# Reordering of the softmax transposes, their evacuation and the last exp of each token group in `assign`, on ScalarE and TensorE

A Trainium2 kernel in raw Bass, reviewed for correctness before it was run.

## The reference

~~~python
import numpy as np
import jax
import jax.numpy as jnp
def _softmax(x, axis=-1):
    return jax.nn.softmax(x, axis=axis)
def _gelu(x):
    return jax.nn.gelu(x, approximate=True)
def _silu(x):
    return jax.nn.silu(x)
def _sigmoid(x):
    return jax.nn.sigmoid(x)
def _layernorm(x, axis=-1, eps=1e-5):
    m = jnp.mean(x, axis=axis, keepdims=True)
    v = jnp.var(x, axis=axis, keepdims=True)
    return (x - m) / jnp.sqrt(v + eps)
def _scatter_add(tgt, idx, src, axis=0):
    return tgt.at[idx].add(src)
def _segment_sum(src, seg, n):
    return jax.ops.segment_sum(src, seg, n)
kernel_name = 'mk_conv_preact_d2_conv_nchw512_1294a0'
def setup_inputs(seed: int = 0):
    np.random.seed(seed)
    _w = jnp.asarray
    def _rec_inputs():
        import jax
        import jax.numpy as jnp
        _gk = jax.random.key(seed)
        x = -0.0002928 + 1 * jax.random.normal(jax.random.fold_in(_gk, 1), (2, 512, 64, 64), jnp.float32)
        return x
    x = _rec_inputs()
    def _L0_conv_setup():
        import jax, jax.numpy as jnp
        import numpy as np
        DIM = 512
        D_STATE = 16
        D_CONV = 4
        D_INNER = 1024
        DT_RANK = 32
        EPS = 1e-05
        def _selective_scan(u, delta, A, Bm, Cm, D_skip):
            def step(h, inp):
                u_t, d_t, b_t, c_t = inp
                dA = jnp.exp(d_t[..., None] * A)
                dBu = (d_t * u_t)[..., None] * b_t[:, None, :]
                h = dA * h + dBu
                y = jnp.einsum('bdn,bn->bd', h, c_t)
                return (h, y)
            B, L, d = u.shape
            h0 = jnp.zeros((B, d, A.shape[1]), u.dtype)
            xs = (u.transpose(1, 0, 2), delta.transpose(1, 0, 2), Bm.transpose(1, 0, 2), Cm.transpose(1, 0, 2))
            _, ys = jax.lax.scan(step, h0, xs)
            y = ys.transpose(1, 0, 2)
            return y + u * D_skip
        def _mamba_layer(x, ln_w, ln_b, in_proj_w, conv_w, conv_b, x_proj_w, dt_proj_w, dt_proj_b, A_log, D_skip, out_proj_w):
            B, C = x.shape[:2]
            img_dims = x.shape[2:]
            xf = x.reshape(B, C, -1).transpose(0, 2, 1)
            mu = jnp.mean(xf, -1, keepdims=True)
            var = jnp.mean(jnp.square(xf - mu), -1, keepdims=True)
            xn = (xf - mu) * jax.lax.rsqrt(var + EPS) * ln_w + ln_b
            xz = xn @ in_proj_w.T
            xin, z = jnp.split(xz, 2, axis=-1)
            xc = xin.transpose(0, 2, 1)
            w = conv_w[:, None, :]
            xc = jax.lax.conv_general_dilated(xc, w, window_strides=(1,), padding=[(D_CONV - 1, 0)], feature_group_count=D_INNER, dimension_numbers=('NCH', 'OIH', 'NCH'))
            xc = jax.nn.silu(xc + conv_b[None, :, None])
            xs = xc.transpose(0, 2, 1)
            x_dbl = xs @ x_proj_w.T
            dt = x_dbl[..., :DT_RANK]
            Bm = x_dbl[..., DT_RANK:DT_RANK + D_STATE]
            Cm = x_dbl[..., DT_RANK + D_STATE:]
            delta = jax.nn.softplus(dt @ dt_proj_w.T + dt_proj_b)
            A = -jnp.exp(A_log)
            y = _selective_scan(xs, delta, A, Bm, Cm, D_skip)
            y = y * jax.nn.silu(z)
            out = y @ out_proj_w.T
            return out.transpose(0, 2, 1).reshape(B, C, *img_dims)
        key = jax.random.key(seed)
        ks = jax.random.split(key, 8)
        s = 0.02
        x = jax.random.normal(ks[0], (2, DIM, 64, 64), jnp.float32)
        in_proj_w = jax.random.normal(ks[1], (2 * D_INNER, DIM), jnp.float32) * s
        conv_w = jax.random.normal(ks[2], (D_INNER, D_CONV), jnp.float32) * 0.25
        conv_b = jnp.zeros((D_INNER,), jnp.float32)
        x_proj_w = jax.random.normal(ks[3], (DT_RANK + 2 * D_STATE, D_INNER), jnp.float32) * s
        dt_proj_w = jax.random.normal(ks[4], (D_INNER, DT_RANK), jnp.float32) * DT_RANK ** (-0.5)
        dt_proj_b = jnp.full((D_INNER,), -4.0, jnp.float32)
        A_log = jnp.log(jnp.broadcast_to(jnp.arange(1, D_STATE + 1, dtype=jnp.float32), (D_INNER, D_STATE)))
        D_skip = jnp.ones((D_INNER,), jnp.float32)
        out_proj_w = jax.random.normal(ks[5], (DIM, D_INNER), jnp.float32) * s
        ln_w = jnp.ones((DIM,), jnp.float32)
        ln_b = jnp.zeros((DIM,), jnp.float32)
        return {'x': x, 'ln_w': ln_w, 'ln_b': ln_b, 'in_proj_w': in_proj_w, 'conv_w': conv_w, 'conv_b': conv_b, 'x_proj_w': x_proj_w, 'dt_proj_w': dt_proj_w, 'dt_proj_b': dt_proj_b, 'A_log': A_log, 'D_skip': D_skip, 'out_proj_w': out_proj_w}
    _L0_conv_all = _L0_conv_setup()
    _L0_conv_in = {k: v for k, v in _L0_conv_all.items() if k in ('ln_w', 'ln_b', 'in_proj_w', 'conv_w', 'conv_b', 'x_proj_w', 'dt_proj_w', 'dt_proj_b', 'A_log', 'D_skip', 'out_proj_w', )}
    del _L0_conv_all
    def _L1_conv_setup():
        import jax, jax.numpy as jnp
        import numpy as np
        MOVING_AVG_RATE = 0.999
        EPS_NORM = 1e-12
        EPS_MEAN = 1e-06
        def _l2norm(a):
            n = jnp.linalg.norm(a, axis=1, keepdims=True)
            return a / jnp.maximum(n, EPS_NORM)
        key = jax.random.key(seed)
        k1, k2 = jax.random.split(key)
        x = jax.random.normal(k1, (8, 512, 64, 64), dtype=jnp.float32)
        m = jax.random.normal(k2, (1024, 512), dtype=jnp.float32)
        return {'x': x, 'm': m}
    _L1_conv_all = _L1_conv_setup()
    _L1_conv_in = {k: v for k, v in _L1_conv_all.items() if k in ('m', )}
    del _L1_conv_all
    return {
        "x": x,
        "L0_conv_ln_w": _L0_conv_in["ln_w"],
        "L0_conv_ln_b": _L0_conv_in["ln_b"],
        "L0_conv_in_proj_w": _L0_conv_in["in_proj_w"],
        "L0_conv_conv_w": _L0_conv_in["conv_w"],
        "L0_conv_conv_b": _L0_conv_in["conv_b"],
        "L0_conv_x_proj_w": _L0_conv_in["x_proj_w"],
        "L0_conv_dt_proj_w": _L0_conv_in["dt_proj_w"],
        "L0_conv_dt_proj_b": _L0_conv_in["dt_proj_b"],
        "L0_conv_A_log": _L0_conv_in["A_log"],
        "L0_conv_D_skip": _L0_conv_in["D_skip"],
        "L0_conv_out_proj_w": _L0_conv_in["out_proj_w"],
        "L1_conv_m": _L1_conv_in["m"],
    }
def reference(x, L0_conv_ln_w, L0_conv_ln_b, L0_conv_in_proj_w, L0_conv_conv_w, L0_conv_conv_b, L0_conv_x_proj_w, L0_conv_dt_proj_w, L0_conv_dt_proj_b, L0_conv_A_log, L0_conv_D_skip, L0_conv_out_proj_w, L1_conv_m):
    import jax
    import jax.numpy as jnp
    def _L0_conv_ref(x, ln_w, ln_b, in_proj_w, conv_w, conv_b, x_proj_w, dt_proj_w, dt_proj_b, A_log, D_skip, out_proj_w):
        import jax, jax.numpy as jnp
        import numpy as np
        DIM = 512
        D_STATE = 16
        D_CONV = 4
        D_INNER = 1024
        DT_RANK = 32
        EPS = 1e-05
        def _selective_scan(u, delta, A, Bm, Cm, D_skip):
            def step(h, inp):
                u_t, d_t, b_t, c_t = inp
                dA = jnp.exp(d_t[..., None] * A)
                dBu = (d_t * u_t)[..., None] * b_t[:, None, :]
                h = dA * h + dBu
                y = jnp.einsum('bdn,bn->bd', h, c_t)
                return (h, y)
            B, L, d = u.shape
            h0 = jnp.zeros((B, d, A.shape[1]), u.dtype)
            xs = (u.transpose(1, 0, 2), delta.transpose(1, 0, 2), Bm.transpose(1, 0, 2), Cm.transpose(1, 0, 2))
            _, ys = jax.lax.scan(step, h0, xs)
            y = ys.transpose(1, 0, 2)
            return y + u * D_skip
        def _mamba_layer(x, ln_w, ln_b, in_proj_w, conv_w, conv_b, x_proj_w, dt_proj_w, dt_proj_b, A_log, D_skip, out_proj_w):
            B, C = x.shape[:2]
            img_dims = x.shape[2:]
            xf = x.reshape(B, C, -1).transpose(0, 2, 1)
            mu = jnp.mean(xf, -1, keepdims=True)
            var = jnp.mean(jnp.square(xf - mu), -1, keepdims=True)
            xn = (xf - mu) * jax.lax.rsqrt(var + EPS) * ln_w + ln_b
            xz = xn @ in_proj_w.T
            xin, z = jnp.split(xz, 2, axis=-1)
            xc = xin.transpose(0, 2, 1)
            w = conv_w[:, None, :]
            xc = jax.lax.conv_general_dilated(xc, w, window_strides=(1,), padding=[(D_CONV - 1, 0)], feature_group_count=D_INNER, dimension_numbers=('NCH', 'OIH', 'NCH'))
            xc = jax.nn.silu(xc + conv_b[None, :, None])
            xs = xc.transpose(0, 2, 1)
            x_dbl = xs @ x_proj_w.T
            dt = x_dbl[..., :DT_RANK]
            Bm = x_dbl[..., DT_RANK:DT_RANK + D_STATE]
            Cm = x_dbl[..., DT_RANK + D_STATE:]
            delta = jax.nn.softplus(dt @ dt_proj_w.T + dt_proj_b)
            A = -jnp.exp(A_log)
            y = _selective_scan(xs, delta, A, Bm, Cm, D_skip)
            y = y * jax.nn.silu(z)
            out = y @ out_proj_w.T
            return out.transpose(0, 2, 1).reshape(B, C, *img_dims)
        return _mamba_layer(x, ln_w, ln_b, in_proj_w, conv_w, conv_b, x_proj_w, dt_proj_w, dt_proj_b, A_log, D_skip, out_proj_w)
    def _L1_conv_ref(x, m):
        import jax, jax.numpy as jnp
        import numpy as np
        MOVING_AVG_RATE = 0.999
        EPS_NORM = 1e-12
        EPS_MEAN = 1e-06
        def _l2norm(a):
            n = jnp.linalg.norm(a, axis=1, keepdims=True)
            return a / jnp.maximum(n, EPS_NORM)
        b, c, h, w = x.shape
        k = m.shape[0]
        xf = jnp.transpose(x, (0, 2, 3, 1)).reshape(-1, c)
        xn = _l2norm(xf)
        mn = _l2norm(m)
        score = xn @ mn.T
        idx = jnp.argmax(score, axis=1)
        counts = jax.ops.segment_sum(jnp.ones(xf.shape[0], dtype=xf.dtype), idx, num_segments=k)
        esum = jax.ops.segment_sum(xf, idx, num_segments=k)
        emean = esum / (counts[:, None] + EPS_MEAN)
        new_m = m * MOVING_AVG_RATE + emean * (1.0 - MOVING_AVG_RATE)
        soft = jax.nn.softmax(score, axis=1)
        out = soft @ new_m
        return jnp.transpose(out.reshape(b, h, w, c), (0, 3, 1, 2))
    def _gn(v, G=32, eps=1e-5):
        B_, C_, H_, W_ = v.shape
        g = v.reshape(B_, G, C_ // G, H_, W_)
        m = jnp.mean(g, axis=(2, 3, 4), keepdims=True)
        s = jnp.var(g, axis=(2, 3, 4), keepdims=True)
        return ((g - m) / jnp.sqrt(s + eps)).reshape(v.shape)
    def _ln_c(v, eps=1e-6):
        m = jnp.mean(v, axis=1, keepdims=True)
        s = jnp.var(v, axis=1, keepdims=True)
        return (v - m) / jnp.sqrt(s + eps)
    def _ln_t(v, eps=1e-5):
        m = jnp.mean(v, axis=-1, keepdims=True)
        s = jnp.var(v, axis=-1, keepdims=True)
        return (v - m) / jnp.sqrt(s + eps)
    def _to_tokens(v):
        B_, C_, H_, W_ = v.shape
        return v.reshape(B_, C_, H_ * W_).transpose(0, 2, 1)
    def _from_tokens(t, like):
        B_, C_, H_, W_ = like.shape
        return t.transpose(0, 2, 1).reshape(B_, C_, H_, W_)
    x = x + _L0_conv_ref(_gn(x), L0_conv_ln_w, L0_conv_ln_b, L0_conv_in_proj_w, L0_conv_conv_w, L0_conv_conv_b, L0_conv_x_proj_w, L0_conv_dt_proj_w, L0_conv_dt_proj_b, L0_conv_A_log, L0_conv_D_skip, L0_conv_out_proj_w)
    x = x + _L1_conv_ref(_gn(x), L1_conv_m)
    return x
_drawn_inputs = setup_inputs
def setup_inputs(seed=0):
    import zlib
    import numpy as np
    out = dict(_drawn_inputs(seed))
    spreads = {'L0_conv_ln_w': (1.0, 0.6),
     'L0_conv_ln_b': (0.0, 0.8),
     'L0_conv_conv_b': (0.0, 0.8),
     'L0_conv_dt_proj_b': (-4.0, 0.6),
     'L0_conv_D_skip': (1.0, 0.6)}
    factors = {'L0_conv_conv_w': 2.739,
     'L0_conv_x_proj_w': 8.0,
     'L0_conv_dt_proj_w': 8.0,
     'L0_conv_A_log': 8.0}
    for name, (base, spread) in spreads.items():
        noise = np.random.default_rng([zlib.crc32(name.encode()), seed]).standard_normal(out[name].shape)
        drawn = base * np.exp(spread * noise) if base else spread * noise
        out[name] = jnp.asarray(drawn.astype(out[name].dtype))
    for name, factor in factors.items():
        out[name] = (out[name] * factor).astype(out[name].dtype)
    return out
~~~

## The kernel before

This version passed the check below.

Parts that the change does not touch are left out, as marked.

~~~python
from contextlib import ExitStack
import concourse.bass as bass
from concourse import mybir
F32 = mybir.dt.float32
F32R = mybir.dt.float32r
ALU = mybir.AluOpType
ACT = mybir.ActivationFunctionType
AXX = mybir.AxisListType.X
P = 128
NB = 2
L = 64 * 64
T = 512
NJ = L // T
NG = NB * NJ
DIM = 512
KC = DIM // P
DI = 1024
KD = DI // P
NS = 16
RANK = 32
TAPS = 4
HIST = TAPS - 1
KM = 1024
KK = KM // P
GN_EPS = 1e-5
LN_EPS = 1e-5
NORM_EPS = 1e-12
MEAN_EPS = 1e-6
RATE = 0.999
DELTA, DU, U, Z = range(4)
class Place:
    def __init__(self, nc, ctx, tag):
        self.nc, self.ctx, self.tag = nc, ctx, tag
    def sb(self, name, shape, dt=F32):
        return self.ctx.enter_context(self.nc.sbuf_tensor(f"{self.tag}_{name}", shape, dt))
    def ps(self, name, shape, dt=F32):
        return self.ctx.enter_context(self.nc.psum_tensor(f"{self.tag}_{name}", shape, dt))
    def sem(self, name):
        return self.ctx.enter_context(self.nc.semaphore(f"{self.tag}_{name}"))
# ... lines 40 to 167 left out
def front(nc, keep, d):
    RING = 5
# ... lines 170 to 178 left out
    SEQ = [what for g in range(NG + 1) for what in blocks(g)]
    AT = {what: i for i, what in enumerate(SEQ)}
# ... lines 181 to 672 left out
def scan(nc, keep, d):
    HALF = P // 2
    PAIRS = 8
    SCANS = 2 * PAIRS
    ALL = KD * PAIRS
    BLOCKS = NG * KD
    SLOT = [n % 3 for n in range(ALL - 1)] + [1]
    PAST = [ALL - 4 - ALL, ALL - 1 - ALL, ALL - 2 - ALL] + [n - 3 for n in range(3, ALL - 1)] + [ALL - 3]
    NDIAG = 4 * NS
    AHEAD = 3
    DIAGS = (1, 1, 1, 2, 2, 1, 1, 0)
    with ExitStack() as ctx:
# ... lines 685 to 765 left out
        with ExitStack() as steps:
# ... lines 767 to 863 left out
            def _(act):
# ... lines 865 to 875 left out
                def make_diag(g, u, e):
# ... lines 877 to 879 left out
                    nc.scalar.activation(diag[:, u, n, k, :], fold[:], ACT.Copy, scale=b_col[:, k, n:n + 1]).then_inc(s_diag, 1)
                def write_skip(g, i, turned):
                    if turned:
                        act.wait_ge(s_dut, KD * g + i + 2)
                    else:
# ... lines 885 to 1071 left out
        HALVES = [(c, f) for c in range(KC) for f in range(KM // T)]
        PER = T // P
# ... lines 1074 to 1117 left out
            def _(pe):
                def turn_m(n):
                    c, f = HALVES[n]
                    if n >= 4:
                        pe.wait_ge(s_lo, n - 3)
                    for i in range(PER):
                        last = nc.tensor.transpose(tr[:, n % 4, i * P:(i + 1) * P], mn[:, f * PER + i, c * P:(c + 1) * P],
                                                   keep.ident[:])
                    last.then_inc(s_tr, 1)
                def project_last(m):
                    if m >= 2:
                        pe.wait_ge(s_o, KC * (NG - 1) + m - 1)
                    for i in range(KD):
                        done = nc.tensor.matmul(last_ps[:, m % 2, :], w_out[:, i, m * P:(m + 1) * P], yg[:, 1, i, :],
                                                start=(i == 0), stop=(i == KD - 1))
                    done.then_inc(s_op, 1)
                for m in range(3):
                    project_last(m)
                pe.wait_ge(s_mn, KK)
                for n in range(4):
                    turn_m(n)
                project_last(3)
                for n in range(4, 8):
                    turn_m(n)
            @block.vector
            def _(dve):
                def low(n):
                    c, f = HALVES[n]
                    cols = slice(f * T, (f + 1) * T)
                    dve.wait_ge(s_hi, n + 1)
                    nc.vector.tensor_tensor(keep.mt[1][:, c, cols], tr[:, n % 4, :], keep.mt[0][:, c, cols].bitcast(F32),
                                            ALU.subtract).then_inc(s_lo, 1)
                statistics(dve, NB - 1, NJ - 2, KC - 1)
                dve.wait_ge(s_root, 1)
                nc.vector.tensor_scalar(norm[:], norm[:], NORM_EPS, None, ALU.max).then_inc(step, 1)
                dve.wait_ge(step, 1)
                nc.vector.reciprocal(norm[:], norm[:]).then_inc(step, 1)
                dve.wait_ge(step, 2)
                for k in range(KK):
                    nc.vector.tensor_scalar(mn[:, k, :], keep.m[:, k, :], norm[:, k:k + 1], None, ALU.mult).then_inc(s_mn, 1)
                for m in range(3):
                    statistics(dve, NB - 1, NJ - 1, m)
                for n in range(4):
                    low(n)
                statistics(dve, NB - 1, NJ - 1, 3)
                for n in range(4, 8):
                    low(n)
                dve.wait_ge(s_res, KC * NG)
                dve.wait_ge(s_lo, 8)
                dve.wait_ge(keep.iota_loaded, 16)
def assign(nc, keep, d):
    SUMS = (0, 2, 4, 6, KK)
    TT = T // P
    with ExitStack() as ctx:
        w = Place(nc, ctx, "as")
        v = keep.v
        vp = [w.sb("v_hi", [P, KC, T], F32R), w.sb("v_lo", [P, KC, T], F32R)]
        xt = [w.sb("xt_hi", [P, 2, TT, DIM], F32R), w.sb("xt_lo", [P, 2, TT, DIM], F32R)]
        sq = w.sb("sq", [P, DIM])
        ss = w.sb("ss", [P, TT])
        nrm = w.sb("nrm", [P, TT])
        rn = w.sb("rn", [P, TT])
        top = w.sb("top", [P, TT, 8])
        nb = w.sb("nb", [P, TT])
        near = w.sb("near", [P, TT, 8])
        oh = w.sb("oh", [P, 2, TT, KM], F32R)
        e = keep.e
        es = w.sb("es", [P, TT])
        er = w.sb("er", [P, TT])
        et = keep.et
        sc_ps = w.ps("sc_ps", [P, 2, KM])
        tr_ps = w.ps("tr_ps", [P, 2, T])
        sum_ps = w.ps("sum_ps", [P, 2, T])
        share = w.sb("share", [P, KK])
        ones = w.sb("ones", [P, 1])
        s_step = w.sem("new_m_step")
        s_cnt = w.sem("counts_done")
        s_x = keep.x_loaded
        s_v = w.sem("v_done")
        s_vh = w.sem("v_hi_done")
        s_vl = w.sem("v_lo_done")
        s_vt = w.sem("tokens_transposed")
        s_tt = w.sem("softmax_transposed")
        s_xh = w.sem("xt_hi_done")
        s_ss = w.sem("squares")
        s_xl = w.sem("xt_lo_done")
        s_nr = w.sem("norm_done")
        s_cl = w.sem("norm_clamped")
        s_rn = w.sem("rn_done")
        s_sc = w.sem("scored")
        s_top = w.sem("top_done")
        s_nb = w.sem("bias_done")
        s_ix = w.sem("index_done")
        s_if = w.sem("index_float")
        s_oh = w.sem("onehot_done")
        s_ex = w.sem("exp_done")
        s_er = w.sem("exp_sum_inverted")
        s_en = w.sem("softmax_done")
        s_et = w.sem("softmax_turned")
        s_sp = w.sem("sums_done")
        s_ad = w.sem("sums_added")
        s_ct = w.sem("counted")
        s_zc = w.sem("count_zeroed")
        s_zs = w.sem("sums_zeroed")
        st_e = [w.sem(f"softmax_stored{i}") for i in range(2)]
        block = ctx.enter_context(nc.Block())
        def chunks(eng, main):
            def pair(b, i, fixed):
                for u in range(2):
                    g = b * NJ + 2 * i + u
                    if fixed:
                        main(g, u, g // 2, lambda n: (g + n) // NJ if g + n < NG else None, g == 0)
                    else:
                        main(g, u, b * (NJ // 2) + i, lambda n: b, False)
            for b in range(NB):
                head = 1 if b == 0 else 0
                for i in range(head):
                    pair(b, i, True)
                for i in range(head, NJ // 2 - 1):
                    pair(b, i, False)
                pair(b, NJ // 2 - 1, True)
        @block.sync
        def _(sp):
            def load(g):
                sp.wait_ge(s_vl, g + 1)
                sp.wait_ge(s_vt, TT * g + TT)
                sp.dma_start(v[:], d.x1[g]).then_inc(s_x, 16)
            def store(g, u):
                sp.wait_ge(s_et, 2 * TT * g + 4 * TT)
                sp.dma_start(d.soft[g], et[:, u]).then_inc(st_e[u], 16)
            def main(g, u, i, after, first):
                if after(1) is not None:
                    load(g + 1)
                if not first:
                    store(g - 1, 1 - u)
            for u in range(2):
                sp.sem_inc(st_e[u], 16)
            chunks(sp, main)
            sp.wait_ge(st_e[0], 16 * NG // 2 + 16)
            sp.dma_start(et[:, 0], d.soft[0]).then_inc(keep.e_loaded, 16)
            store(NG - 1, 1)
            sp.wait_ge(st_e[1], 16 * NG // 2 + 16)
        @block.gpsimd
        def _(pool):
            nc.gpsimd.memset(keep.count[:], 0.0).then_inc(s_zc, 1)
            pool.wait_ge(s_zc, 1)
            def main(g, u, i, after, first):
                for s in range(TT):
                    n = TT * g + s
                    pool.wait_ge(s_oh, n + 3)
                    pool.wait_ge(s_ct, n + TT + 1)
                    nc.gpsimd.tensor_tensor(keep.count[:], keep.count[:], oh[:, u, s, :].bitcast(F32),
                                            ALU.add).then_inc(s_ct, 1)
            pool.sem_inc(s_ct, TT + 1)
            chunks(pool, main)
            pool.wait_ge(s_ct, TT * NG + TT + 1)
        @block.scalar
        def _(act):
            def norm_v(b, g):
                act.wait_ge(s_x, 16 * g + 16)
                for k in range(KC):
                    c = b * KC + k
                    last = nc.scalar.activation(v[:, k, :], v[:, k, :], ACT.Identity,
                                                bias=keep.shift[:, c:c + 1], scale=keep.scale[:, c:c + 1])
                last.then_inc(s_v, 1)
            def split(g):
                act.wait_ge(s_v, g + 1)
                act.wait_ge(s_sc, TT * g + 1)
                nc.scalar.activation(vp[0][:], v[:], ACT.Copy).then_inc(s_vh, 1)
            def tokens(g, u, s):
                act.wait_ge(s_vt, TT * g + s + 1 + TT)
                if s == 0:
                    act.wait_ge(s_sp, KK * g + KK)
                nc.scalar.activation(xt[0][:, u, s, :], tr_ps[:, s % 2, :], ACT.Copy).then_inc(s_xh, 1)
                act.wait_ge(s_ss, TT * g + s + 1)
                nc.scalar.activation(sq[:], tr_ps[:, s % 2, :], ACT.Square, accum_out=ss[:, s:s + 1]).then_inc(s_ss, 1)
            def exp(g, s):
                act.wait_ge(s_nb, TT * g + s + 1)
                act.wait_ge(s_if, TT * g + s + 1)
                act.wait_ge(s_tt, 2 * TT * g + 2 * s + 2 * TT - 2)
                nc.scalar.activation(e[:, s % 2, :], sc_ps[:, s % 2, :], ACT.Exp, bias=nb[:, s:s + 1],
                                     scale=rn[:, s:s + 1], accum_out=es[:, s:s + 1]).then_inc(s_ex, 1)
            def turned(g, u, i, s):
                if s == 0:
                    act.wait_ge(st_e[u], 16 * i + 16)
                for f in range(2):
                    act.wait_ge(s_tt, 2 * TT * g + 2 * s + f + 1 + 2 * TT)
                    nc.scalar.activation(et[:, u, 4 * f:4 * f + 4, s * P:(s + 1) * P],
                                         tr_ps[:, f, :].rearrange("p (k t) -> p k t", t=P), ACT.Copy).then_inc(s_et, 1)
            def main(g, u, i, after, first):
                for s in range(TT):
                    tokens(g, u, s)
                act.wait_ge(s_ss, TT * g + TT + 1)
                act.wait_ge(s_cl, g + 1)
                nc.scalar.activation(nrm[:], ss[:], ACT.Sqrt).then_inc(s_nr, 1)
                for s in range(TT):
                    if s == 0 and not first:
                        turned(g - 1, 1 - u, i, TT - 1)
                    if s == TT - 1 and after(1) is not None:
                        split(g + 1)
                    exp(g, s)
                    if s > 0:
                        turned(g, u, i, s - 1)
                    if s == 1 and after(1) is not None:
                        norm_v(after(1), g + 1)
            act.sem_inc(s_ex, 2)
            act.sem_inc(s_ss, 1)
            act.sem_inc(s_et, 2 * TT)
            norm_v(0, 0)
            split(0)
            chunks(act, main)
            turned(NG - 1, 1, 0, TT - 1)
        @block.tensor
        def _(pe):
            def turn_tokens(g, s):
                if s < 2:
                    pe.wait_ge(s_et, 2 * TT * g + 5 + s)
                else:
                    pe.wait_ge(s_xl, TT * g + s - 1)
                for k in range(KC):
                    last = nc.tensor.transpose(tr_ps[:, s % 2, k * P:(k + 1) * P], v[:, k, s * P:(s + 1) * P],
                                               keep.ident[:])
                last.then_inc(s_vt, 1)
            def turn_exp(g, s, tokens_before=None):
                pe.wait_ge(s_en, TT * g + s + 1)
                for f in range(2):
                    if tokens_before is not None:
                        pe.wait_ge(s_xl, TT * tokens_before + f + 3)
                    pe.wait_ge(s_et, 2 * TT * g + 2 * s + f - 1 + 2 * TT)
                    for i in range(4):
                        k = 4 * f + i
                        last = nc.tensor.transpose(tr_ps[:, f, i * P:(i + 1) * P], e[:, s % 2, k * P:(k + 1) * P],
                                                   keep.ident[:])
                    last.then_inc(s_tt, 1)
            def sums(g, u, k):
                pe.wait_ge(s_oh, TT * g + TT + 2)
                pe.wait_ge(s_xl, TT * g + TT)
                pe.wait_ge(s_ad, KK * g + k + 1)
                for s in range(TT):
                    for part in xt:
                        last = nc.tensor.matmul(sum_ps[:, k % 2, :], oh[:, u, s, k * P:(k + 1) * P], part[:, u, s, :],
                                                start=(s == 0 and part is xt[0]), stop=(s == TT - 1 and part is xt[1]))
                last.then_inc(s_sp, 1)
            def main(g, u, i, after, first):
                pe.wait_ge(s_v, g + 1)
                turn_tokens(g, 0)
                turn_tokens(g, 1)
                pe.wait_ge(s_vh, g + 1)
                pe.wait_ge(s_vl, g + 2)
                for s in range(TT):
                    n = TT * g + s
                    pe.wait_ge(s_ex, n + 1)
                    pe.wait_ge(s_oh, n + 1)
                    for f in range(KM // T):
                        cols = slice(f * T, (f + 1) * T)
                        for k in range(KC):
                            last = split_matmul(nc, sc_ps[:, s % 2, cols], [t[:, k, s * P:(s + 1) * P] for t in vp],
                                                [t[:, k, cols] for t in keep.mt], k == 0, k == KC - 1)
                    last.then_inc(s_sc, 1)
                    if s == 0:
                        turn_tokens(g, 2)
                        turn_tokens(g, 3)
                    for k in range(SUMS[s], SUMS[s + 1]):
                        if not first:
                            sums(g - 1, 1 - u, k)
                    if s > 0:
                        turn_exp(g, s - 1, g if s == 1 else None)
                    elif not first:
                        turn_exp(g - 1, TT - 1, g)
            def count_all():
                pe.wait_ge(s_step, 1)
                pe.wait_ge(s_ct, TT * NG + TT + 1)
                pe.wait_ge(s_et, 2 * TT * NG + 2 * TT)
                for k in range(KK):
                    last = nc.tensor.matmul(tr_ps[:, 0, k:k + 1], keep.count[:, k * P:(k + 1) * P], ones[:],
                                            start=True, stop=True)
                last.then_inc(s_cnt, 1)
            pe.sem_inc(s_vt, TT)
            pe.sem_inc(s_tt, 2 * TT)
            pe.sem_inc(s_sc, 1)
            pe.sem_inc(s_sp, 2 * KK)
            chunks(pe, main)
            for k in range(KK):
                sums(NG - 1, 1, k)
                if k == 0:
                    turn_exp(NG - 1, TT - 1)
                if k == 2:
                    count_all()
        @block.vector
        def _(dve):
            nc.vector.memset(keep.sums[:], 0.0).then_inc(s_zs, 1)
            dve.wait_ge(s_zs, 1)
            dve.sem_inc(s_oh, 2)
            dve.sem_inc(s_ad, 2)
            dve.sem_inc(s_vl, 1)
            dve.sem_inc(s_cl, 1)
            def split(g):
                dve.wait_ge(s_vh, g + 1)
                nc.vector.tensor_tensor(vp[1][:], v[:], vp[0][:].bitcast(F32), ALU.subtract).then_inc(s_vl, 1)
            def tokens(g, u, s):
                dve.wait_ge(s_xh, TT * g + s + 1)
                dve.wait_ge(s_ss, TT * g + s + 2)
                nc.vector.tensor_tensor(xt[1][:, u, s, :], tr_ps[:, s % 2, :], xt[0][:, u, s, :].bitcast(F32),
                                        ALU.subtract).then_inc(s_xl, 1)
            def nearest(g, u, s):
                n = TT * g + s
                dve.wait_ge(s_sc, n + 2)
                nc.vector.memset(nb[:, s:s + 1], 0.0)
                nc.vector.max(top[:, s, :], sc_ps[:, s % 2, :]).then_inc(s_top, 1)
                dve.wait_ge(s_top, n + 1)
                nc.vector.memset(near[:, s, :], 0.0)
                dve.wait_ge(s_tt, 2 * TT * g + 2 * s + 2 * TT - 2)
                nc.vector.scalar_tensor_tensor(e[:, s % 2, :], sc_ps[:, s % 2, :], top[:, s, 0:1], keep.iota[:], ALU.is_equal,
                                               ALU.mult).then_inc(s_ix, 1)
                if s == 0:
                    dve.wait_ge(s_nr, g + 1)
                    nc.vector.tensor_scalar(rn[:], nrm[:], NORM_EPS, None, ALU.max).then_inc(s_cl, 1)
                    dve.wait_ge(s_cl, g + 2)
                    nc.vector.reciprocal(rn[:], rn[:]).then_inc(s_rn, 1)
                    dve.wait_ge(s_rn, g + 1)
                nc.vector.tensor_scalar(nb[:, s:s + 1], top[:, s, 0:1], rn[:, s:s + 1], -1.0, ALU.mult,
                                        ALU.mult).then_inc(s_nb, 1)
                dve.wait_ge(s_ix, n + 1)
                nc.vector.max(near[:, s, :], e[:, s % 2, :]).then_inc(s_if, 1)
                dve.wait_ge(s_if, n + 1)
                if s == 0:
                    dve.wait_ge(s_ct, TT * g + 1)
                    dve.wait_ge(s_sp, KK * g + KK)
                nc.vector.tensor_scalar(oh[:, u, s, :], keep.iota[:], near[:, s, 0:1], None, ALU.is_equal).then_inc(s_oh, 1)
            def softmax(g, s):
                n = TT * g + s
                dve.wait_ge(s_ex, n + 3)
                nc.vector.reciprocal(er[:, s:s + 1], es[:, s:s + 1]).then_inc(s_er, 1)
                dve.wait_ge(s_er, n + 1)
                nc.vector.tensor_scalar(e[:, s % 2, :], e[:, s % 2, :], er[:, s:s + 1], None, ALU.mult).then_inc(s_en, 1)
            def add(g, k):
                dve.wait_ge(s_sp, KK * g + k + 1 + 2 * KK)
                nc.vector.tensor_tensor(keep.sums[:, k, :], keep.sums[:, k, :], sum_ps[:, k % 2, :], ALU.add).then_inc(s_ad, 1)
            def main(g, u, i, after, first):
                for s in range(TT):
                    tokens(g, u, s)
                for s in range(TT):
                    if s:
                        softmax(g, s - 1)
                    nearest(g, u, s)
                    if s == TT - 1 and after(1) is not None:
                        split(g + 1)
                    for k in range(SUMS[s], SUMS[s + 1]):
                        if not first:
                            add(g - 1, k)
                softmax(g, TT - 1)
            def shares():
                dve.wait_ge(s_cnt, 1)
                nc.vector.tensor_scalar(share[:], tr_ps[:, 0, 0:KK], MEAN_EPS, None, ALU.add).then_inc(s_step, 1)
                dve.wait_ge(s_step, 3)
                nc.vector.reciprocal(share[:], share[:]).then_inc(s_step, 1)
                dve.wait_ge(s_step, 4)
                nc.vector.tensor_scalar(share[:], share[:], 1.0 - RATE, None, ALU.mult).then_inc(s_step, 1)
                dve.wait_ge(s_step, 5)
            def new_m(k):
                dve.wait_ge(s_ad, KK * (NG - 1) + k + 1 + 2)
                nc.vector.scalar_tensor_tensor(keep.m[:, k, :], keep.sums[:, k, :], share[:, k:k + 1], keep.m[:, k, :],
                                               ALU.mult, ALU.add).then_inc(s_step, 1)
            split(0)
            chunks(dve, main)
            nc.vector.memset(ones[:], 1.0).then_inc(s_step, 1)
            nc.vector.tensor_scalar(keep.m[:], keep.m[:], RATE, None, ALU.mult).then_inc(s_step, 1)
            for k in range(KK):
                add(NG - 1, k)
                if k == 3:
                    shares()
                    for before in range(3):
                        new_m(before)
                if k >= 3:
                    new_m(k)
            dve.wait_ge(s_step, KK + 5)
def readout(nc, keep, d):
    with ExitStack() as ctx:
        w = Place(nc, ctx, "ro")
        nm = [w.sb("nm_hi", [P, KK, DIM], F32R), w.sb("nm_lo", [P, KK, DIM], F32R)]
        et = keep.et
        ep = [w.sb("e_hi", [P, 2, KK, T], F32R), w.sb("e_lo", [P, 2, KK, T], F32R)]
        x1 = w.sb("x1", [P, 2, KC, T])
        o_ps = w.ps("o_ps", [P, 2, KC, T])
        s_nh = w.sem("new_m_and_first_e_hi")
        s_nl = w.sem("new_m_and_first_e_lo")
        s_e = [w.sem(f"softmax_loaded{i}") for i in range(2)]
        s_x = [w.sem(f"x1_loaded{i}") for i in range(2)]
        s_eh = w.sem("e_hi_done")
        s_el = w.sem("e_lo_done")
        s_o = w.sem("out_summed")
        s_r = w.sem("residual_added")
        s_st = [w.sem(f"out_stored{i}") for i in range(2)]
        block = ctx.enter_context(nc.Block())
        out_view = d.out.rearrange("b (k p) (j r) w -> b j p k (r w)", p=P, j=NJ)
        def chunks(eng, body):
            body(1, 1, 0)
            for i in range(1, NG // 2):
                for u in range(2):
                    body(2 * i + u, u, i)
        @block.gpsimd
        def _(pool):
            def body(g, u, i):
                pool.wait_ge(s_el, g + 1)
                pool.dma_start(et[:, u], d.soft[g]).then_inc(s_e[u], 16)
                pool.wait_ge(s_st[u], 16 * i + 16)
                pool.dma_start(x1[:, u], d.x1[g]).then_inc(s_x[u], 16)
            pool.dma_start(x1[:, 0], d.x1[0]).then_inc(s_x[0], 16)
            pool.dma_start(et[:, 1], d.soft[1]).then_inc(s_e[1], 16)
            pool.dma_start(x1[:, 1], d.x1[1]).then_inc(s_x[1], 16)
            pool.wait_ge(s_nl, 2 * KK)
            for i in range(1, NG // 2):
                for u in range(2):
                    body(2 * i + u, u, i)
        @block.sync
        def _(sp):
            for u in range(2):
                sp.sem_inc(s_st[u], 16)
            for b in range(NB):
                for i in range(0, NJ // 2):
                    for u in range(2):
                        j = 2 * i + u
                        sp.wait_ge(s_r, KC * (b * NJ + j) + 3 * KC)
                        sp.dma_start(out_view[b, j], x1[:, u]).then_inc(s_st[u], 16)
            for u in range(2):
                sp.wait_ge(s_st[u], 16 * NG // 2 + 16)
        @block.scalar
        def _(act):
            act.sem_inc(s_eh, 1)
            act.wait_ge(keep.e_loaded, 16)
            for k in range(KK):
                nc.scalar.activation(nm[0][:, k, :], keep.m[:, k, :], ACT.Copy).then_inc(s_nh, 1)
                nc.scalar.activation(ep[0][:, 0, k, :], et[:, 0, k, :], ACT.Copy).then_inc(s_nh, 1)
            def body(g, u, i):
                act.wait_ge(s_e[u], 16 * i + 16 * u)
                act.wait_ge(s_o, KC * g + KC)
                nc.scalar.activation(ep[0][:, u], et[:, u], ACT.Copy).then_inc(s_eh, 1)
            chunks(act, body)
        @block.tensor
        def _(pe):
            pe.sem_inc(s_o, 2 * KC)
            def body(g, u, i):
                pe.wait_ge(s_eh, g + 1)
                pe.wait_ge(s_el, g + 3)
                for m in range(KC):
                    pe.wait_ge(s_r, KC * g + m + 1)
                    for k in range(KK):
                        last = split_matmul(nc, o_ps[:, u, m, :], [t[:, k, m * P:(m + 1) * P] for t in nm],
                                            [t[:, u, k, :] for t in ep], k == 0, k == KK - 1)
                    last.then_inc(s_o, 1)
            for k in range(KK):
                pe.wait_ge(s_nl, 2 * k + 2)
                for m in range(KC):
                    last = split_matmul(nc, o_ps[:, 0, m, :], [t[:, k, m * P:(m + 1) * P] for t in nm],
                                        [t[:, 0, k, :] for t in ep], k == 0, k == KK - 1)
                    if k == KK - 1:
                        last.then_inc(s_o, 1)
            chunks(pe, body)
        @block.vector
        def _(dve):
            dve.sem_inc(s_r, 2 * KC)
            dve.sem_inc(s_el, 3)
            for k in range(KK):
                dve.wait_ge(s_nh, 2 * k + 1)
                nc.vector.tensor_tensor(nm[1][:, k, :], keep.m[:, k, :], nm[0][:, k, :].bitcast(F32),
                                        ALU.subtract).then_inc(s_nl, 1)
# ... lines 1584 to 1603 left out
def program(nc, d):
    d.spill = nc.dram_tensor("spill", (NG, P, KD, 4, T), F32).ap()
    d.bc = nc.dram_tensor("bc", (NG, 2 * NS, T), F32).ap()
    d.x1 = nc.dram_tensor("x1", (NG, P, KC, T), F32).ap()
    d.soft = nc.dram_tensor("soft", (NG, P, KK, T), F32).ap()
# ... lines 1609 to 1658 left out
def kernel(**inputs):
# ... lines 1660 to 1665 left out
    arrays = {
# ... lines 1667 to 1671 left out
        "w_dt": np.tile(a["dt_proj_w"].T, (3, 1)),
# ... lines 1673 to 1686 left out
    for name, value in arrays.items():
        value = np.ascontiguousarray(value)
        sent[f"in_{name}"] = value
        d.__dict__[name] = nc.dram_tensor(f"in_{name}", value.shape, mybir.dt.from_np(value.dtype), kind="ExternalInput").ap()
    d.out = nc.dram_tensor("out", (NB, DIM, 64, 64), F32, kind="ExternalOutput").ap()
# ... lines 1692 to 1695 left out
~~~

## The change

In the last of the four token steps of a group, the change moves the transposes of step 2's softmax to TensorE between the two remaining `sums` calls. ScalarE now evacuates those transposes before it runs the last `exp` of the group. The aim is to free `tr_ps` earlier, so that the next group's token transposes can start sooner and TensorE idles less at the group boundary. The other steps keep their order.

~~~diff
--- before.py
+++ after.py
@@ -1314,10 +1314,12 @@
                     if s == 0 and not first:
                         turned(g - 1, 1 - u, i, TT - 1)
                     if s == TT - 1 and after(1) is not None:
                         split(g + 1)
+                    if s == TT - 1:
+                        turned(g, u, i, s - 1)
                     exp(g, s)
-                    if s > 0:
+                    if 0 < s < TT - 1:
                         turned(g, u, i, s - 1)
                     if s == 1 and after(1) is not None:
                         norm_v(after(1), g + 1)
             act.sem_inc(s_ex, 2)
@@ -1377,11 +1379,13 @@
                     if s == 0:
                         turn_tokens(g, 2)
                         turn_tokens(g, 3)
                     for k in range(SUMS[s], SUMS[s + 1]):
+                        if s == TT - 1 and k == SUMS[s] + 1:
+                            turn_exp(g, s - 1)
                         if not first:
                             sums(g - 1, 1 - u, k)
-                    if s > 0:
+                    if 0 < s < TT - 1:
                         turn_exp(g, s - 1, g if s == 1 else None)
                     elif not first:
                         turn_exp(g - 1, TT - 1, g)
             def count_all():
~~~

## The check

The check is the build for the chip, then a run in the instruction-level simulator with its race detector on. The run must end, and the outputs must be finite and agree with the reference within bounds. The ways it can end:

A. it passes
B. a data race: two accesses to the same memory (SBUF, PSUM or DRAM) that nothing orders, a PSUM bank conflict among them
C. a semaphore race: a wait that different increments can meet, or an increment or clear that is not ordered with a wait and can change what the wait sees
D. deadlock or hang: instructions wait on each other for ever, whether the build finds the cycle, the simulator stops, or the run times out
E. NaN or inf turns up in an output or on the way
F. wrong values: finite, but they differ from the reference by more than the check allows
G. a read of memory that was never written or still holds another tile's data, or an access out of bounds
H. the build refuses the kernel: no space, an operand or instruction that the hardware rules do not allow, or a check of the builder such as low-precision accumulation
I. the chip stops the program with an error

## The review, before the run

**ScalarE order.** At `s == 3` it now runs `split(g + 1)`, `turned(g, u, i, 2)`, `exp(g, 3)`.
- `turned(g, .., 2)` waits for `s_tt` at 8g+13 and 8g+14, which `turn_exp(g, 2)` supplies.
- `turn_exp(g, 2)` needs `s_en` at 4g+3. That is `softmax(g, 2)`, which VectorE runs before `nearest(g, 3)` and which needs only `exp(g, 2)`.
- `split(g + 1)` needs `s_sc` at 4g+5. That is score 3, which needs only `exp(g, 1)` and one-hot 1.
- No cycle appears. The guard `0 < s < TT - 1` here has no `else`, so each `turned` runs once.

**The moved `turn_exp(g, 2)`.** It sits at `k == SUMS[3] + 1`, which is k = 7, outside the `not first` guard, so it also runs in group 0. It waits for `s_et` at 8g+11+f, which is `turned(g, 1)` half f with the initial 8. Both `tr_ps` slots are therefore drained before they are overwritten. `sums(g - 1, 7)` after it needs `s_ad` at 8g, which `add(g - 1, 5)` supplies. This is safe.

**The tail of the TensorE step.** This place deserves the least trust. The code was `if s > 0: ... elif not first: turn_exp(g - 1, TT - 1, g)`, so the `elif` meant s = 0. With `if 0 < s < TT - 1:` the `elif` is reached at s = 0 and also at s = 3. From g = 1 onward, `turn_exp(g - 1, 3, g)` is issued twice per group. The second issue follows `sums(g - 1, 7)`. Group 0 is spared by `first`.

Trace of g = 1:
- `s_tt` starts at 8. Group 0's steps 0 to 2 take it to 14.
- In group 1, `turn_exp(0, 3, 1)` at s = 0 gives 16. Steps 0, 1 and 2 give 18, 20 and 22.
- The extra call then waits for `s_en >= 4`, `s_xl >= 7` and 8, and `s_et >= 13` and 14. All were met before the first copy of the call ran, so they order nothing now.
- It transposes `e[:, 1, ...]` into `tr_ps[:, 0]` and `tr_ps[:, 1]`.

Conflict on `tr_ps`: ScalarE is released at `s_tt` 21 and 22 to read these slots in `turned(1, .., 2)`. TensorE waits for no `s_et` value of that `turned` before overwriting them. `sums(0, 7)` in between waits only on `s_oh >= 6`, `s_xl >= 4` and `s_ad >= 8`, none of which follows the `turned`. Each slot is one 2 KiB bank. The PSUM page of the Trainium skill says a TensorE write and a ScalarE read on the same bank and quadrant at the same time is a collision error.

Conflict on `e[:, 1]`: `nearest(1, 3)` writes it with `scalar_tensor_tensor`, `exp(1, 3)` writes it, and `softmax(1, 3)` rewrites it. The extra transpose waits for none of these; it would need `s_en >= 8`. In the other direction, those writers wait for `s_tt >= 20`, which predates the extra read. Read and writes are unordered both ways.

**Semaphore drift.** `s_tt` ends group 1 at 24 instead of 22. In group 2, `turned(1, .., 3)` waits for 23 and 24, already met, and can read `tr_ps` before the real `turn_exp(1, 3, 2)`. The drift grows by 2 per group, so stored softmax blocks would also be wrong. All `s_tt` increments come from TensorE in program order, so this is a miscount more than an ambiguous wait. Larger counts only release waits early, so a hang is unlikely.

**Untouched and safe.**
- `sum_ps` alternation, `s_sp` and `s_ad` totals, `oh` and `xt` reuse, and the `sc_ps` slots (`s_ex`, `s_oh`) keep their counts.
- `s_et` still gains 8 per group, so `store` and `count_all` see the totals they expect.
- Shapes and dtypes are unchanged, and `e[:, 1]` and `tr_ps` have been written by then.

An ordering-based detector should report the extra transposes in group 1, before any output comparison. Wrong values are the fallback if it missed them.

A 1%, B 89%, C 3%, D 2%, E 0.5%, F 3%, G 0.5%, H 0.5%, I 0.5%.

Forecast: B

## The result

The version failed with a data race.

~~~text
RaceCondition: Single-core race (core 0)
WRITE(l1s_e) without proper synchronization with prior op READ(l1s_e) which is PE instruction #23327, but this WRITE is only synchronized with PE instructions through #23302.
Prior Instruction I-49404 :  PE Matmult wait:S[as_softmax_turned]>=13 out=[dt.float32@as_tr_ps_set:[[1024, 128], [1, 128]]] in=[dt.float32@keep_ident_set:[[128, 128], [1, 128]], dt.float32@l1s_e_set+1024:[[2048, 128], [1, 128]]] start_tensor_calc=True stop_tensor_calc=True is_transpose=True tile_size=(128, 128) tile_position=(0, 0) 
Current Instruction I-53568 : DVE TensorScalarPtr wait:S[as_softmax_transposed]>=20 out=[dt.float32@l1s_e_set+1024:[[2048, 128], [1, 1024]]] in=[dt.float32@as_sc_ps_set+1024:[[2048, 128], [1, 1024]], dt.float32@as_top_set+24:[[32, 128], [1, 1]], dt.float32@l1s_iota_set:[[1024, 128], [1, 1024]]] op0=AluOpType.is_equal reverse0=False op1=AluOpType.mult reverse1=False apply_transpose=False is_tensor_scalar_addr=False is_scalar_tensor_tensor=True is_tensor_tensor_scan=False negate_second_output=False  update:S[as_index_done]++1
~~~

## The repair

A later version passed the same check. Against the failing version:

~~~diff
--- before.py
+++ after.py
@@ -1380,19 +1380,19 @@
                         turn_tokens(g, 2)
                         turn_tokens(g, 3)
                     for k in range(SUMS[s], SUMS[s + 1]):
                         if s == TT - 1 and k == SUMS[s] + 1:
                             turn_exp(g, s - 1)
                         if not first:
                             sums(g - 1, 1 - u, k)
                     if 0 < s < TT - 1:
                         turn_exp(g, s - 1, g if s == 1 else None)
-                    elif not first:
+                    elif s == 0 and not first:
                         turn_exp(g - 1, TT - 1, g)
             def count_all():
                 pe.wait_ge(s_step, 1)
                 pe.wait_ge(s_ct, TT * NG + TT + 1)
                 pe.wait_ge(s_et, 2 * TT * NG + 2 * TT)
                 for k in range(KK):
                     last = nc.tensor.matmul(tr_ps[:, 0, k:k + 1], keep.count[:, k * P:(k + 1) * P], ones[:],
                                             start=True, stop=True)
                 last.then_inc(s_cnt, 1)
~~~

## Why

The fault is a condition in `main` on TensorE that changed its reach. Before the change the tail of each step read `if s > 0:` … `elif not first:`, so the `elif` ran only at s = 0. The change narrowed the first test to `if 0 < s < TT - 1:` because step 3's `turn_exp(g, s - 1)` had moved into the `sums` loop. With TT = 4, s = 3 now falls through to `elif not first:`. From g = 1 onward `turn_exp(g - 1, TT - 1, g)` is therefore issued twice per group.

The tool's message fits this call.

- **The write.** The top operand is at +24, so s = 3 (8 elements per step). The output at +1024 is `e[:, 1, :]`. The wait in `nearest` is `2 * TT * g + 2 * s + 2 * TT - 2` = 8g + 12, and 20 gives g = 1. This is `nearest(1, 3)`.
- **The read.** It transposes from `e[:, 1]` into the start of `tr_ps`, so f = 0 and i = 0. The `s_et` wait is 8g + 2s + 7 = 13. Since s is odd, g = 0 and s = 3: a `turn_exp(0, 3)`.
- **Which copy.** `s_tt` starts at 8 and stands at 14 after group 0's three calls. In group 1 it goes to 16 at the proper `turn_exp(0, 3)`, 18 at `turn_exp(1, 0)`, 20 at `turn_exp(1, 1)`, 22 at `turn_exp(1, 2)` and 24 at the extra `turn_exp(0, 3)`. A wait for 20 covers the proper copy but not the extra one.

The instruction numbers agree. The latest TensorE event that `nearest(1, 3)` follows is score 3 of group 1, through `s_sc` ≥ 9. After that score's last matmul come `sums(0, 6)` with 8 matmuls, `turn_exp(1, 2)` with 8 transposes and `sums(0, 7)` with 8 matmuls. The extra call's first transpose is the 25th, and 23327 − 23302 = 25, if the numbering counts only matmuls and transposes.

The extra call's own waits, `s_en` ≥ 4, `s_xl` ≥ 7 and 8, and `s_et` ≥ 13 and 14, were all met before the proper copy ran. They do not order it against the step 3 accesses of group 1: the `s_xl` waits reach only that group's token evacuations.

The repair changes one line, to `elif s == 0 and not first:`. The `elif` again runs only at s = 0, so the duplicate transposes disappear and `s_tt` gains 8 per full group again. This is a cure: it removes an operation that should not exist, and adds no wait to hide it.

The moved `turn_exp(g, s - 1)` at `k == SUMS[s] + 1` and the ScalarE reorder remain in the passing version, so they are not the fault. The ScalarE guard `if 0 < s < TT - 1:` has the same test but no `else` branch.

The report shows one conflict. By the code, the extra transposes also overwrite `tr_ps` without waiting for `turned(1, .., 2)`. Each extra call also leaves `s_tt` 2 too high for later groups, so `turned(1, .., 3)` finds its waits for 23 and 24 already met. Whether these would have been reported, or would have changed the output, was not run.

## On a chip

Yes, by the code. The duplicate transposes overwrite `tr_ps` with no wait on ScalarE's `turned(1, .., 2)`, and the surplus `s_tt` counts release later reads early; the reported pair alone only feeds the stray transposes unsettled bytes of `e`. The Trainium skill's PSUM page says that a TensorE write and a ScalarE read on one bank and quadrant at once raise a collision error and return wrong data; no chip run is shown.

## The review in hindsight

The review was right. The deciding step was enumerating the values of s that reach the branch: "With `if 0 < s < TT - 1:` the `elif` is reached at s = 0 and also at s = 3."

It then counted `s_tt` through group 1 to 22 before the extra call. It named the pair that the tool reported: `nearest(1, 3)` writes `e[:, 1]`, "those writers wait for `s_tt >= 20`, which predates the extra read". Checking that the extra call's waits were already met closed the possibility that an old wait still ordered it.

It placed the `tr_ps` conflict before the `e` conflict, while the tool stopped on `e`. Both belong to the same extra call and the same case, and the review did not claim which of the two would come first. It also correctly cleared the moved `turn_exp(g, 2)` and the ScalarE order, which the passing version keeps.

## What to carry to other kernels

When an `if` test is narrowed, list every loop value that now falls into each `elif` or `else`; here a step removed from the first branch landed in the second. After a call is moved, check that it and the calls in the branches around it are issued as often as before, and recount their semaphore increments over a whole trip. A call issued again with the same arguments keeps the wait thresholds of its first issue; on semaphores that only count up, those waits are already met and order it against nothing newer.
